# A change to a kernel

A Trainium2 kernel in raw Bass for eight cores. Each change is traced through the code before it is run; then its result is given, and at the end why.

## The inputs

From the reference program:

~~~python
kernel_name = 'mk_seq_preln_d1_jaxref_1024_cc2df4'
def setup_inputs(seed: int = 0):
    np.random.seed(seed)
    _w = jnp.asarray
    def _L0_attn_setup():
        import jax, jax.numpy as jnp
        import numpy as np
        N_EMBD = 1024
        N_HEAD = 16
        HEAD_SIZE = 64
        LN_EPS = 0.001
        key = jax.random.key(seed)
        ks = jax.random.split(key, 7)
        B, S, D, H, E = (4, 2048, N_EMBD, N_HEAD, HEAD_SIZE)
        x = jax.random.normal(ks[0], (B, S, D), dtype=jnp.float32)
        scale = 1.0 / np.sqrt(D)
        Wq = jax.random.normal(ks[1], (H, D, E), dtype=jnp.float32) * scale
        Wk = jax.random.normal(ks[2], (H, D, E), dtype=jnp.float32) * scale
        Wv = jax.random.normal(ks[3], (H, D, E), dtype=jnp.float32) * scale
        Wo = jax.random.normal(ks[4], (H * E, D), dtype=jnp.float32) * scale
        gamma = jnp.ones((D,), dtype=jnp.float32)
        beta = jnp.zeros((D,), dtype=jnp.float32)
        return {'x': x, 'Wq': Wq, 'Wk': Wk, 'Wv': Wv, 'Wo': Wo, 'gamma': gamma, 'beta': beta}
    _L0_attn_in = _L0_attn_setup()
    def _L0_ffn_setup():
        import jax, jax.numpy as jnp
        import numpy as np
        DIM = 1024
        HIDDEN = 3072
        SCALE = 1.0 / 127.0
        def _dequant(w_int, dtype):
            return w_int.astype(dtype) * jnp.asarray(SCALE, dtype)
        key = jax.random.key(seed)
        k_x, k_g, k_u, k_d = jax.random.split(key, 4)
        x = jax.random.normal(k_x, (4, 2048, DIM), dtype=jnp.float32)
        w_gate = jax.random.randint(k_g, (HIDDEN, DIM), -127, 128, dtype=jnp.int32)
        w_up = jax.random.randint(k_u, (HIDDEN, DIM), -127, 128, dtype=jnp.int32)
        w_down = jax.random.randint(k_d, (DIM, HIDDEN), -127, 128, dtype=jnp.int32)
        return {'x': x, 'w_gate': w_gate, 'w_up': w_up, 'w_down': w_down}
    _L0_ffn_in = _L0_ffn_setup()
    _d = {
        "L0_attn_x": _L0_attn_in["x"],
        "L0_attn_Wq": _L0_attn_in["Wq"],
        "L0_attn_Wk": _L0_attn_in["Wk"],
        "L0_attn_Wv": _L0_attn_in["Wv"],
        "L0_attn_Wo": _L0_attn_in["Wo"],
        "L0_attn_gamma": _L0_attn_in["gamma"],
        "L0_attn_beta": _L0_attn_in["beta"],
        "L0_ffn_w_gate": _L0_ffn_in["w_gate"],
        "L0_ffn_w_up": _L0_ffn_in["w_up"],
        "L0_ffn_w_down": _L0_ffn_in["w_down"],
    }
    _x0 = _d["L0_attn_x"]
    _d["L0_attn_x"] = jax.random.normal(jax.random.fold_in(jax.random.key(seed), 1), (16, 2048, 1024), dtype=_x0.dtype)
    del _x0
    return _d
~~~

## The kernel

This version passes the check below. Parts that the changes do not touch are left out, as marked.

~~~python
import numpy as np
import concourse.bass as bass
import concourse.mybir as mybir
from concourse.alu_op_type import AluOpType
from concourse.bass_utils import run_bass_kernel_spmd
from collections import namedtuple
from contextlib import ExitStack
F32 = mybir.dt.float32
BF16 = mybir.dt.bfloat16
I32 = mybir.dt.int32
ACT = mybir.ActivationFunctionType
AX = mybir.AxisListType
ALU = AluOpType
NCORE = 8
B_TOT = 16
SEQ = 2048
D = 1024
NHC = 24
NCH = 8
LN_EPS_PRE = 1e-5
LN_EPS_3 = 1e-3
QRING = 8
ARING = 16
NPB = 4
FILL = [(x[:-1], int(x[-1])) for x in """q4 q5 q6 q7 b0 k4 nq1 k5 b1 k6 b2 k7 b3 v4 nk1 v5 s1 v6 b4 v7 b5
t0 b6 t1 b7 t2 t3 w0 w1 q0 q1 w2 w3 q2 q3 k0 w4 w5 nq0 k1 k2 k3 w6 w7 v0 nk0 v1 v2 s0 v3""".split()]
TICKS = {"q": 8, "k": 8, "v": 8, "w": 8, "b": 1, "nq": 1, "nk": 1, "t": 4, "s": 1}
LN1_STAT = {("q", 3): (2, 0), ("k", 3): (2, 1), ("q", 5): (1, 2), ("k", 6): (1, 3)}
LN1_R = {("k", 0): (2, 0), ("w", 6): (2, 1), ("q", 6): (1, 2), ("k", 7): (1, 3)}
LN1_Z = {("w", 4): (2, 0), ("w", 7): (2, 1), ("q", 7): (1, 2), ("v", 4): (1, 3)}
LN3_A = {("q", 0): 0, ("q", 2): 1, ("nq", 0): 2, ("v", 0): 3}
LN3_R = {("q", 0): 0, ("q", 2): 1, ("nq", 0): 2, ("v", 0): 3}
LN3_X = {("q", 1): 0, ("q", 3): 1, ("k", 1): 2, ("v", 1): 3}
LN2_S0 = {("w", 2): 0, ("k", 0): 1, ("k", 2): 2, ("v", 2): 3}
LN2_S1 = {("w", 3): 0, ("w", 4): 1, ("k", 3): 2, ("s", 0): 3}
LN2_R = {("w", 3): 0, ("w", 4): 1, ("k", 3): 2, ("s", 0): 3}
LN2_Z = {("q", 2): 0, ("w", 5): 1, ("w", 6): 2, ("v", 3): 3}
TAIL = {0: "b0 b1", 1: "b2 b3 b4", 2: "b5 b6 b7", 3: "w0 w1", 6: "w2 w3", 9: "w4 w5", 12: "w6 w7"}
TAIL_DVE = {0: "b0 b1", 1: "b2 b3 b4", 2: "b5 b6 b7", 3: "w0 w1", 4: "a0", 6: "x0 w2 w3", 7: "s0 a1",
            9: "z0 x1 w4 w5", 10: "s1 a2", 12: "z1 x2 w6 w7", 13: "s2 a3", 15: "z2 x3", 16: "s3", 18: "z3"}
TAIL_ACT = {5: "f0", 8: "g0 f1", 11: "g1 f2", 14: "g2 f3", 17: "g3"}
SEMS = """d_cf d_gb d_cb d_ce d_xin d_xr0 d_xr1 d_xr2 d_x1s0 d_x1s1 d_x1s2 d_z2s d_wo d_zi0 d_zi1
d_wd0 d_wd1 d_wd2 d_xf0 d_xf1 d_xf2 d_o0 d_o1 d_o2 ex sc av mk anc sln inv fmm fed fea sq bnd st1
rln r1 zd st3 r3 xb vs vx st2 r2 z2d tmm tev gmm umm silu hm dmm oadd""".split()
Sems = namedtuple("Sems", SEMS)
# ... lines 46 to 49 left out
    def now(self, name):
        return self.get(name, 0)
def ntiles(g):
    return 4 * (g % 4) + 4
def width(g, tau):
    j = tau - 4 * (g % 4)
    return (512, 0) if j <= 0 else (512 - 128 * j, 128 * j)
def first_step(g):
    return sum(8 * ntiles(c) for c in range(g))
NSTEP = first_step(NCH)
NDUO = NSTEP // 2
TILE_OF = [(g, pr, tau) for g in range(NCH) for pr in range(8) for tau in range(ntiles(g))]
def chunk_of(g, kind, i):
    if kind in ("b", "w"):
        return g - 1
    if kind == "t":
        return g + 1
    if kind in ("q", "k", "v"):
        return g if i >= 4 else g + 1
    return g if i == 1 else g + 1
def here(g, kind, i):
    if kind == "t" and g == NCH - 1:
        return True
    return 0 <= chunk_of(g, kind, i) < NCH
def normed(g):
    return 1 <= g <= NCH
def named(text):
    return [(x[0], int(x[1:])) for x in text.split()]
def order(g):
    if g != NCH - 1:
        return FILL
    rest = [x for x in FILL if x[0] != "t"]
    at = {j: [("t", i)] for i, j in enumerate((("b", 5), ("w", 0), ("w", 2), ("w", 4)))}
    return [y for x in rest for y in [x] + at.get(x, [])]
def ticks(g, kind, i):
    return TICKS[kind] if here(g, kind, i) else min(2, TICKS[kind])
def portions(g):
    items = [(k, i, ticks(g, k, i)) for k, i in order(g)]
    if g < 0 or g >= NCH:
        return [[(k, i, 0, n) for k, i, n in items]]
    steps = [width(g, tau)[0] + 100 for _ in range(8) for tau in range(ntiles(g))]
    left, every = sum(n for _, _, n in items), sum(steps)
    out, at, pos = [], 0, 0
    for m in range(0, len(steps), 2):
        room = -(-left * (steps[m] + steps[m + 1]) // every)
        every -= steps[m] + steps[m + 1]
        duo = []
        while at < len(items) and room > 0:
            k, i, n = items[at]
            take = min(n - pos, room)
            duo.append((k, i, pos, pos + take))
            pos, room, left = pos + take, room - take, left - take
            if pos == n:
                at, pos = at + 1, 0
                if n == 1 and every > 0 and ntiles(g) > 4:
                    break
        out.append(duo)
    return out
PORTIONS = {g: portions(g) for g in range(-1, NCH + 1)}
def ended(g, m):
    return [(kind, i) for kind, i, lo, hi in PORTIONS[g][m] if hi == ticks(g, kind, i)]
def on_act(g, kind):
    return kind in ("q", "k", "v") and (g < 0 or g % 4 < 2 or (g % 4 == 2 and kind == "v"))
GROUPS = [(g, k, i) for g in range(-1, NCH + 1) for k, i in order(g) if here(g, k, i)]
GROUP_NO = {key: f + 1 for f, key in enumerate(GROUPS)}
EMPTIED = [(0, 0)]
for _g, _k, _i in GROUPS:
    _d, _a = EMPTIED[-1]
    EMPTIED.append((_d, _a + 1) if on_act(_g, _k) else (_d + 1, _a))
def kent(seq, c, p):
    if seq == 0:
        return c * 8 + p
    return ((0, 1, 8, 9, 16, 17, 24, 25), (2, 3, 4, 5, 6, 7, 10, 11),
            (12, 13, 14, 15, 18, 19, 20, 21), (22, 23, 26, 27, 28, 29, 30, 31))[c][p]
def vent(seq, t, half):
    if seq == 0:
        return half * 16 + t
    if half == 0:
        return t if t < 4 else t + 4
    return 4 + t if t < 4 else 16 + t
def seq_of(c, kind, i):
    return 16 * c + 8 * (i // 4) + (4 if kind == "k" else 0) + i % 4
def norm_no(c, kind, i):
    return 4 * c + 2 * i + (1 if kind == "nk" else 0)
NORMS = sorted(((norm_no(chunk_of(g, k, i), k, i), (g, k, i)) for g, k, i in GROUPS if k in ("nq", "nk")))
def build_program():
    nc = bass.Bass("TRN2", target_bir_lowering=False, dynamic_dma_scratch_size=8192)
    dx = nc.dram_tensor("x", [2 * SEQ, D], F32, kind="ExternalInput")
    dwq = nc.dram_tensor("wq", [8, 128, D], F32, kind="ExternalInput")
    dwk = nc.dram_tensor("wk", [8, 128, D], F32, kind="ExternalInput")
    dwv = nc.dram_tensor("wv", [8, 128, D], F32, kind="ExternalInput")
    dwo = nc.dram_tensor("wo", [8, 128, D], F32, kind="ExternalInput")
    dwg = nc.dram_tensor("wg", [NHC, 128, D], I32, kind="ExternalInput")
    dwu = nc.dram_tensor("wu", [NHC, 128, D], I32, kind="ExternalInput")
    dwd = nc.dram_tensor("wd", [NHC, 128, D], I32, kind="ExternalInput")
    dgb = nc.dram_tensor("gb", [128, 2 * D], F32, kind="ExternalInput")
    dcb = nc.dram_tensor("cb", [128, 1384], F32, kind="ExternalInput")
    dcf = nc.dram_tensor("cf", [128, 138], F32, kind="ExternalInput")
    dx1 = nc.dram_tensor("x1", [2 * SEQ, D], F32, kind="Internal")
    dz2 = nc.dram_tensor("z2", [2 * SEQ, D], BF16, kind="Internal")
    dout = nc.dram_tensor("o", [2 * SEQ, D], F32, kind="ExternalOutput")
    base = 8320
    def at(name, shape, dtype, offset):
        return nc.alloc_sbuf_tensor_at(name, shape, dtype, offset=base + offset)
# ... lines 154 to 163 left out
    bet = at("bet", [128, D], F32, 167936)
    xin = at("xin", [128, D], F32, 172032)
    zb = at("zb", [128, 4, D], BF16, 176128)
    xr = [at("xr%d" % i, [128, D], F32, 184320 + 4096 * i) for i in range(3)]
# ... lines 168 to 205 left out
    mv1 = [small[:, 18 + 2 * i:20 + 2 * i] for i in range(4)]
# ... lines 207 to 213 left out
    bns = [small[:, 82 + 12 * k:94 + 12 * k] for k in range(3)]
    def onesw(pr):
        return cb[:, 295 - pr:359 - pr]
    def esel(pr):
        return cb[:, 360 + 128 * pr:488 + 128 * pr]
    def qent(g, p):
        return (8 * g + p) % QRING
    def aent(g, p):
        return (8 * g + p) % ARING
    def xbuf(c, i):
        return (xin, xr[0], xr[1], xr[2])[i] if c == 0 else xin
    def rows(dram, c, i):
        t = 4 * c + i
        return dram[128 * t:128 * t + 128, :]
    with ExitStack() as stack:
        ent = stack.enter_context
        s01 = ent(nc.psum_tensor("s01", [128, 2, 512], F32))
        s23 = ent(nc.psum_tensor("s23", [128, 2, 512], F32))
        p4 = ent(nc.psum_tensor("p4", [128, 512], F32))
        p5 = ent(nc.psum_tensor("p5", [128, 512], F32))
        p6 = ent(nc.psum_tensor("p6", [128, 512], F32))
        p7 = ent(nc.psum_tensor("p7", [128, 512], F32))
        spair = [s01, s23]
        fbank = [p6, p7]
# ... lines 238 to 240 left out
        S = Sems(*[ent(nc.semaphore(name)) for name in SEMS])
        d_w = [ent(nc.semaphore("d_w%d" % i)) for i in range(24)]
        d_x0 = [ent(nc.semaphore("d_x0_%d" % i)) for i in range(4)]
# ... lines 244 to 269 left out
        def _(pe):
# ... lines 271 to 273 left out
            def emptied(f):
                if on_act(*GROUPS[f - 1][:2]):
                    pe.wait_ge(S.fea, EMPTIED[f][1])
                else:
                    pe.wait_ge(S.fed, EMPTIED[f][0])
            def all_emptied(f):
                pe.wait_ge(S.fed, EMPTIED[f][0])
                if EMPTIED[f][1]:
                    pe.wait_ge(S.fea, EMPTIED[f][1])
            def project(w_of, rhs_of, lo, hi, bank):
# ... lines 284 to 289 left out
                if hi == 8:
                    last.then_inc(S.fmm, 1)
            def fill(g, kind, i, lo, hi):
                if not here(g, kind, i):
                    return
                f = GROUP_NO[g, kind, i]
                if lo == 0 and f > 2:
                    emptied(f - 2)
                bank = fbank[f % 2]
                if kind in ("q", "k"):
                    w = wq if kind == "q" else wk
                    if lo == 0 and g <= 0 and chunk_of(g, kind, i) == 0:
                        pe.wait_ge(d_w[i + (8 if kind == "k" else 0)], 16)
                    if lo == 0 and (kind, i) == ("q", 0):
                        all_emptied(GROUP_NO[g, "t", 3])
# ... lines 305 to 340 left out
                elif kind == "t":
# ... lines 342 to 350 left out
                    if hi == 4:
                        last.then_inc(S.fmm, 1)
            def scores(step):
                g, pr, tau = TILE_OF[step]
                w, off = width(g, tau)
                if step == first_step(g):
                    all_emptied(GROUP_NO[g - 1, "v", 3])
                elif (pr, tau) == (4, 0):
                    all_emptied(GROUP_NO[g, "s", 1])
                if step >= 2:
                    pe.wait_ge(S.ex, step - 1)
                ke, qe, c = kent(g // 4, tau // 4, pr), qent(g, pr), 128 * (tau % 4)
                for h in range(2):
                    r = slice(64 * h, 64 * h + 64)
                    last = pe.matmul(spair[step % 2][:, h, 0:w], kb[r, ke, c:c + 128],
                                     qb[r, qe, off:off + w], start=True, stop=True,
                                     tile_position=(64 * h, 0), skip_group_check=True)
                last.then_inc(S.sc, 1)
            def values(t):
                g, pr, tau = TILE_OF[t]
                w, off = width(g, tau)
                pe.wait_ge(S.ex, t + 1)
                if tau >= 4 * (g % 4):
                    pe.wait_ge(S.mk, n("mk"))
                if (pr, tau) == (4, 4 * (g % 4)):
                    all_emptied(GROUP_NO[g, "v", 7])
                if tau == 0:
                    if t > 0:
                        pe.wait_ge(S.anc, 8 * g + pr)
                    if pr == 0 and g > 0:
                        pe.wait_ge(S.inv, g)
                end = tau == ntiles(g) - 1
                ve = vent(g // 4, tau, pr // 4)
                for h in range(2):
                    r = slice(64 * h, 64 * h + 64)
                    hc = 128 * (pr % 4) + 64 * h
                    pe.matmul(p4[r, off:off + w], vb[:, ve, hc:hc + 64], pb[t % NPB][:, h, 0:w],
                              start=(tau == 0), stop=end, tile_position=(0, 64 * h),
                              skip_group_check=True)
                for h in range(2):
                    r = slice(64 * h, 64 * h + 64)
                    last = pe.matmul(p5[r, off:off + w], onesw(pr), pb[t % NPB][:, h, 0:w],
                                     start=(pr == 0 and tau == 0), stop=(pr == 7 and end),
                                     tile_position=(0, 64 * h), skip_group_check=True)
                last.then_inc(S.av, 1)
            for kind, i, lo, hi in PORTIONS[-1][0]:
                fill(-1, kind, i, lo, hi)
            for g in range(NCH):
                for m, portion in enumerate(PORTIONS[g]):
                    step = first_step(g) + 2 * m
                    scores(step)
                    scores(step + 1)
                    if step >= 2:
                        values(step - 2)
                        values(step - 1)
                    for kind, i, lo, hi in portion:
                        fill(g, kind, i, lo, hi)
            for t in range(NSTEP - 2, NSTEP):
                values(t)
            def turn(c, i):
                pe.wait_ge(d_zi[i % 2], n("zi%d" % (i % 2), 16))
                if n("turn") > 2:
                    pe.wait_ge(S.tev, n.now("turn") - 2)
                elif n.now("turn") == 1:
                    all_emptied(len(GROUPS))
                tb = fbank[i % 2][:].bitcast(BF16)
                for dc in range(8):
                    last = pe.transpose(tb[:, 128 * dc:128 * dc + 128],
                                        zi[i % 2][:, 128 * dc:128 * dc + 128], ident)
                last.then_inc(S.tmm, 1)
# ... lines 421 to 459 left out
        def _(v):
            n = Tally()
            v.wait_ge(S.d_cf, 16)
            def norm_stats(src, parts, half):
                st = v.bn_stats(parts[:, 6 * half:6 * half + 6], src[:, 512 * half:512 * half + 512])
                if half == 1:
                    st.then_inc(S.bnd, 1)
                    n("bnd")
            def norm_sums(parts, mv, done):
                v.wait_ge(S.bnd, n.now("bnd"))
                v.bn_aggr(mv, parts).then_inc(done, 1)
            def stats1(c, i):
                t = 4 * c + i
                if c == 0:
                    v.wait_ge(d_x0[i], 16)
                else:
                    v.wait_ge(S.d_xin, 16 * (t - 3))
                if t > 0:
                    v.wait_ge(S.st1, t)
                for half in range(2):
                    norm_stats(xbuf(c, i), bns[0], half)
                norm_sums(bns[0], mv1[t % 4], S.st1)
            def z_of(c, i):
                t = 4 * c + i
                v.wait_ge(S.r1, t + 1)
                if c > 0:
                    v.wait_ge(S.fmm, GROUP_NO[c - 2, "t", i])
                v.tensor_scalar(zb[:, i, :], xbuf(c, i)[:], mv1[t % 4][:, 0:1], r1s[t % 16],
                                ALU.subtract, ALU.mult).then_inc(S.zd, 1)
            def evac(g, kind, i):
                f = GROUP_NO[g, kind, i]
                c = chunk_of(g, kind, i)
                bank = fbank[f % 2]
                v.wait_ge(S.fmm, f)
                if kind == "q":
                    v.tensor_copy(qb[:, qent(c, i), :], bank[:]).then_inc(S.fed, 1)
                elif kind == "k":
                    v.tensor_copy(kb[:, kent(c // 4, c % 4, i), :], bank[:]).then_inc(S.fed, 1)
                elif kind == "v":
                    half, t = divmod(i, 4)
# ... lines 500 to 546 left out
            def ln3_a(t):
                if t == 0:
                    v.wait_ge(S.d_gb, 32)
                v.wait_ge(S.st3, t + 1)
                v.scalar_tensor_tensor(yb[:], yb[:], mv3[t % 2][:, 0:1], gam[:], ALU.subtract,
                                       ALU.mult).then_inc(S.vx, 1)
                n("vx")
            def ln3_x(t):
                v.wait_ge(S.r3, t + 1)
                v.wait_ge(S.xb, t + 1)
                v.wait_ge(S.vx, n.now("vx"))
                v.scalar_tensor_tensor(xr[t % 3][:], yb[:], r3s[t % 2], xr[t % 3][:], ALU.mult,
                                       ALU.add).then_inc(S.vx, 1)
                n("vx")
            def ln2_s(t, half):
                if half == 0:
                    v.wait_ge(S.vx, 2 * (t + 1))
                    if t > 0:
                        v.wait_ge(S.st2, t)
                norm_stats(xr[t % 3], bns[2], half)
                if half == 1:
                    norm_sums(bns[2], mv2[t % 2], S.st2)
            def ln2_z(t):
                v.wait_ge(S.r2, t + 1)
                if t > 0:
                    v.wait_ge(S.d_z2s, 16 * t)
                v.tensor_scalar(z2b[:], xr[t % 3][:], mv2[t % 2][:, 0:1], r2s[t % 2],
                                ALU.subtract, ALU.mult).then_inc(S.z2d, 1)
            def after(g, kind, i):
                key = (kind, i)
                if here(g, kind, i) and not on_act(g, kind):
                    evac(g, kind, i)
                if normed(g):
                    if key in LN3_A:
                        ln3_a(4 * (g - 1) + LN3_A[key])
                    if key in LN3_X:
                        ln3_x(4 * (g - 1) + LN3_X[key])
                    if key in LN2_S0:
                        ln2_s(4 * (g - 1) + LN2_S0[key], 0)
                    if key in LN2_S1:
                        ln2_s(4 * (g - 1) + LN2_S1[key], 1)
                    if key in LN2_Z:
                        ln2_z(4 * (g - 1) + LN2_Z[key])
                if key in LN1_STAT:
                    d, j = LN1_STAT[key]
                    if 1 <= g + d < NCH:
                        stats1(g + d, j)
                if key in LN1_Z:
                    d, j = LN1_Z[key]
                    if 1 <= g + d < NCH:
                        z_of(g + d, j)
            stats1(0, 0)
            for i in range(1, 4):
                stats1(0, i)
                z_of(0, i - 1)
            z_of(0, 3)
            for kind, i in ended(-1, 0):
                after(-1, kind, i)
            v.wait_ge(S.d_cb, 16)
            for m in range(NDUO + 2):
                if m >= 2:
                    t = 2 * m - 3
# ... lines 609 to 621 left out
                    g = TILE_OF[2 * m][0]
                    for kind, i in ended(g, m - first_step(g) // 2):
                        after(g, kind, i)
            def tail(kind, i):
                t = 4 * (NCH - 1) + i
                if kind in ("b", "w"):
                    evac(NCH, kind, i)
                elif kind == "a":
                    ln3_a(t)
                elif kind == "x":
                    ln3_x(t)
                elif kind == "s":
                    ln2_s(t, 0)
                    ln2_s(t, 1)
                elif kind == "z":
                    ln2_z(t)
# ... lines 638 to 658 left out
        def _(a):
# ... lines 660 to 663 left out
            def rsqrt(out, var, tmp, eps, done):
                a.activation(tmp, var, ACT.Ln, bias=eps, scale=1.0).then_inc(S.rln, 1)
                a.wait_ge(S.rln, n("rln"))
                a.activation(out, tmp, ACT.Exp, scale=-0.5).then_inc(done, 1)
            def r1_of(c, i):
                t = 4 * c + i
                a.wait_ge(S.st1, t + 1)
                rsqrt(r1s[t % 16], mv1[t % 4][:, 1:2], lnt[0][t % 2], eps1, S.r1)
            def r3_of(t):
                a.wait_ge(S.st3, t + 1)
                rsqrt(r3s[t % 2], mv3[t % 2][:, 1:2], lnt[1][t % 2], eps3, S.r3)
            def r2_of(t):
                a.wait_ge(S.st2, t + 1)
                rsqrt(r2s[t % 2], mv2[t % 2][:, 1:2], lnt[2][t % 2], eps1, S.r2)
            def evac(g, kind, i):
                f = GROUP_NO[g, kind, i]
                bank = fbank[f % 2]
                a.wait_ge(S.fmm, f)
                c = chunk_of(g, kind, i)
                if kind == "q":
                    out = qb[:, qent(c, i), :]
                elif kind == "k":
                    out = kb[:, kent(c // 4, c % 4, i), :]
                else:
                    half, t = divmod(i, 4)
                    out = vb[:, vent(c // 4, 4 * (c % 4) + t, half), :]
                a.activation(out, bank[:], ACT.Copy).then_inc(S.fea, 1)
            def after(g, kind, i):
                key = (kind, i)
                if here(g, kind, i) and on_act(g, kind):
                    evac(g, kind, i)
                if normed(g) and key in LN3_R:
                    r3_of(4 * (g - 1) + LN3_R[key])
                if normed(g) and key in LN2_R:
                    r2_of(4 * (g - 1) + LN2_R[key])
                if key in LN1_R:
                    d, j = LN1_R[key]
                    if 1 <= g + d < NCH:
                        r1_of(g + d, j)
            for i in range(4):
                r1_of(0, i)
            for kind, i in ended(-1, 0):
                after(-1, kind, i)
            for m in range(NDUO + 2):
                t = 2 * m - 3
                if m >= 2 and TILE_OF[t][1:] == (7, ntiles(TILE_OF[t][0]) - 1):
                    g = TILE_OF[t][0]
# ... lines 711 to 730 left out
                    g = TILE_OF[2 * m][0]
                    for kind, i in ended(g, m - first_step(g) // 2):
                        after(g, kind, i)
            def turned(c, i):
                a.wait_ge(S.tmm, n("turn"))
                a.activation(z2t[c % 2][:, :, 128 * i:128 * i + 128],
                             fbank[i % 2][:].bitcast(BF16).rearrange("p (d t) -> p d t", d=8),
                             ACT.Copy).then_inc(S.tev, 1)
# ... lines 739 to 756 left out
        def _(g_):
# ... lines 758 to 761 left out
            for half in range(2):
# ... lines 763 to 766 left out
                for i in range(4):
                    g_.dma_start(wv[:, half, 2 * i:2 * i + 2, :].rearrange("p a b -> p (a b)"),
                                 dwv[4 * half + i, :, :]).then_inc(d_w[16 + 4 * half + i], 16)
            g_.dma_start(cb[:, 360:1384], dcb[:, 360:1384]).then_inc(S.d_ce, 16)
            for i in range(8):
                g_.dma_start(wo[:, i, :], dwo[i, :, :]).then_inc(S.d_wo, 16)
            def after(g, kind, i):
                if here(g, kind, i) and kind in ("q", "k"):
                    j = seq_of(chunk_of(g, kind, i), kind, i)
                    if j >= 4:
                        g_.wait_ge(S.fmm, GROUP_NO[NORMS[j // 4 - 1][1]])
                    f = GROUP_NO[g, kind, i]
                    if on_act(g, kind):
                        g_.wait_ge(S.fea, EMPTIED[f][1])
                    else:
                        g_.wait_ge(S.fed, EMPTIED[f][0])
                    c = chunk_of(g, kind, i)
                    src = qb[:, qent(c, i), :] if kind == "q" else kb[:, kent(c // 4, c % 4, i), :]
                    g_.tensor_tensor(sqb[:, i % 4, :], src, src, ALU.mult).then_inc(S.sq, 1)
                if normed(g) and kind == "w" and i % 2:
                    t = 4 * (g - 1) + i // 2
                    if t == 0:
                        g_.wait_ge(S.d_gb, 32)
                    g_.wait_ge(S.fed, EMPTIED[GROUP_NO[g, kind, i]][0])
                    g_.tensor_tensor(xr[t % 3][:], xr[t % 3][:], bet[:], ALU.add).then_inc(S.xb, 1)
            def ffn_weight(b):
                if b < 48:
                    src = dwu if b % 2 else dwg
                    g_.dma_start(fw[b][:], src[b // 2, :, :]).then_inc(d_w[b // 2], 16)
                else:
                    g_.dma_start(fw[b][:], dwd[b - 48, :, :]).then_inc(d_wd[(b - 48) // 8], 16)
            FREES = {("q", 7): (12, 16), ("k", 7): (16, 20), ("v", 7): (20, 28)}
            for g in range(-1, NCH):
# ... lines 800 to 827 left out
        def _(y):
# ... lines 829 to 832 left out
            def load_x(t):
                y.wait_ge(S.zd, 1 if t == 4 else t)
                if t < 4 * NCH:
                    y.dma_start(xin[:], rows(dx, 0, t)).then_inc(S.d_xin, 16)
            def load_xr(t):
                if t < 4 * NCH:
                    y.dma_start(xr[t % 3][:], rows(dx, 0, t)).then_inc(d_xr[t % 3], 16)
# ... lines 840 to 845 left out
            def load_zi(u):
                if u < 4 * NCH:
                    y.dma_start(zi[u % 2][:], rows(dz2, 0, u)).then_inc(d_zi[u % 2], 16)
            def store_x1(t):
                y.wait_ge(S.vx, 2 * (t + 1))
                y.dma_start(rows(dx1, 0, t), xr[t % 3][:]).then_inc(d_x1s[t % 3], 16)
            def store_z2(t):
                y.wait_ge(S.z2d, t + 1)
                y.dma_start(rows(dz2, 0, t), z2b[:]).then_inc(S.d_z2s, 16)
                y.wait_ge(d_x1s[t % 3], 16 * (t // 3 + 1))
                load_xr(t + 3)
            for g in range(-1, NCH):
                if g == NCH - 1:
                    y.wait_ge(S.zd, 4 * NCH)
                    y.wait_ge(S.d_z2s, 16 * 4)
                    load_zi(0)
                    load_zi(1)
                for m in range(len(PORTIONS[g])):
                    for key in ended(g, m):
                        if g == NCH - 1 and key in (("t", 0), ("t", 1)):
                            y.wait_ge(S.fmm, GROUP_NO[(g,) + key])
                            load_zi(2 + key[1])
                        if normed(g) and key in LN3_X:
                            store_x1(4 * (g - 1) + LN3_X[key])
                        if normed(g) and key in LN2_Z:
                            store_z2(4 * (g - 1) + LN2_Z[key])
                        if key in LN1_Z:
                            d, j = LN1_Z[key]
                            if 1 <= g + d < NCH:
                                load_x(4 * (g + d) + j + 1)
            def load_xf(u):
                if u < 4 * NCH:
                    y.dma_start(xr[u % 3][:], rows(dx1, 0, u)).then_inc(d_xf[u % 3], 16)
            for i in range(2, 4):
                y.wait_ge(S.fmm, GROUP_NO[NCH - 1, "t", i])
                load_zi(2 + i)
            for i in range(4):
# ... lines 883 to 899 left out
_NC_CACHE = [None]
# ... lines 901 to 912 left out
    bet = np.asarray(inputs["L0_attn_beta"], dtype=np.float32)
# ... lines 914 to 957 left out
~~~

## The check

Each version is built for the chip and then run in the instruction-level simulator with its race detector on. The run must end, and the outputs must be finite and agree with the reference within bounds. A version can fail by a data race, a semaphore race, a deadlock, NaN or inf, wrong values, a read of memory that it has not written, or a refusal by the build. The simulator fills memory that was never written with NaN and refuses most reads of bytes that still belong to an earlier tile.

## Change 1, to the kernel above

~~~diff
--- before.py
+++ after.py
@@ -22,24 +22,16 @@
 QRING = 8
 ARING = 16
 NPB = 4
+XDMA = 0
 FILL = [(x[:-1], int(x[-1])) for x in """q4 q5 q6 q7 b0 k4 nq1 k5 b1 k6 b2 k7 b3 v4 nk1 v5 s1 v6 b4 v7 b5
 t0 b6 t1 b7 t2 t3 w0 w1 q0 q1 w2 w3 q2 q3 k0 w4 w5 nq0 k1 k2 k3 w6 w7 v0 nk0 v1 v2 s0 v3""".split()]
 TICKS = {"q": 8, "k": 8, "v": 8, "w": 8, "b": 1, "nq": 1, "nk": 1, "t": 4, "s": 1}
-LN1_STAT = {("q", 3): (2, 0), ("k", 3): (2, 1), ("q", 5): (1, 2), ("k", 6): (1, 3)}
-LN1_R = {("k", 0): (2, 0), ("w", 6): (2, 1), ("q", 6): (1, 2), ("k", 7): (1, 3)}
-LN1_Z = {("w", 4): (2, 0), ("w", 7): (2, 1), ("q", 7): (1, 2), ("v", 4): (1, 3)}
-LN3_A = {("q", 0): 0, ("q", 2): 1, ("nq", 0): 2, ("v", 0): 3}
-LN3_R = {("q", 0): 0, ("q", 2): 1, ("nq", 0): 2, ("v", 0): 3}
-LN3_X = {("q", 1): 0, ("q", 3): 1, ("k", 1): 2, ("v", 1): 3}
-LN2_S0 = {("w", 2): 0, ("k", 0): 1, ("k", 2): 2, ("v", 2): 3}
-LN2_S1 = {("w", 3): 0, ("w", 4): 1, ("k", 3): 2, ("s", 0): 3}
-LN2_R = {("w", 3): 0, ("w", 4): 1, ("k", 3): 2, ("s", 0): 3}
-LN2_Z = {("q", 2): 0, ("w", 5): 1, ("w", 6): 2, ("v", 3): 3}
+PIECE = {"t": 0.7, "u": 0.9, "o": 0.8, "a": 1.35, "x": 1.3, "e": 0.7, "f": 0.9, "z": 0.8}
 TAIL = {0: "b0 b1", 1: "b2 b3 b4", 2: "b5 b6 b7", 3: "w0 w1", 6: "w2 w3", 9: "w4 w5", 12: "w6 w7"}
 TAIL_DVE = {0: "b0 b1", 1: "b2 b3 b4", 2: "b5 b6 b7", 3: "w0 w1", 4: "a0", 6: "x0 w2 w3", 7: "s0 a1",
             9: "z0 x1 w4 w5", 10: "s1 a2", 12: "z1 x2 w6 w7", 13: "s2 a3", 15: "z2 x3", 16: "s3", 18: "z3"}
 TAIL_ACT = {5: "f0", 8: "g0 f1", 11: "g1 f2", 14: "g2 f3", 17: "g3"}
-SEMS = """d_cf d_gb d_cb d_ce d_xin d_xr0 d_xr1 d_xr2 d_x1s0 d_x1s1 d_x1s2 d_z2s d_wo d_zi0 d_zi1
+SEMS = """d_cf d_gb d_cb d_ce d_xin d_xr0 d_xr1 d_xr2 d_x1s0 d_x1s1 d_x1s2 d_z2s d_xb d_wo d_zi0 d_zi1
 d_wd0 d_wd1 d_wd2 d_xf0 d_xf1 d_xf2 d_o0 d_o1 d_o2 ex sc av mk anc sln inv fmm fed fea sq bnd st1
 rln r1 zd st3 r3 xb vs vx st2 r2 z2d tmm tev gmm umm silu hm dmm oadd""".split()
 Sems = namedtuple("Sems", SEMS)
@@ -81,41 +73,156 @@
     rest = [x for x in FILL if x[0] != "t"]
     at = {j: [("t", i)] for i, j in enumerate((("b", 5), ("w", 0), ("w", 2), ("w", 4)))}
     return [y for x in rest for y in [x] + at.get(x, [])]
-def ticks(g, kind, i):
-    return TICKS[kind] if here(g, kind, i) else min(2, TICKS[kind])
-def portions(g):
-    items = [(k, i, ticks(g, k, i)) for k, i in order(g)]
-    if g < 0 or g >= NCH:
-        return [[(k, i, 0, n) for k, i, n in items]]
-    steps = [width(g, tau)[0] + 100 for _ in range(8) for tau in range(ntiles(g))]
-    left, every = sum(n for _, _, n in items), sum(steps)
-    out, at, pos = [], 0, 0
-    for m in range(0, len(steps), 2):
-        room = -(-left * (steps[m] + steps[m + 1]) // every)
-        every -= steps[m] + steps[m + 1]
-        duo = []
-        while at < len(items) and room > 0:
-            k, i, n = items[at]
-            take = min(n - pos, room)
-            duo.append((k, i, pos, pos + take))
-            pos, room, left = pos + take, room - take, left - take
-            if pos == n:
-                at, pos = at + 1, 0
-                if n == 1 and every > 0 and ntiles(g) > 4:
-                    break
-        out.append(duo)
-    return out
-PORTIONS = {g: portions(g) for g in range(-1, NCH + 1)}
+def fixed(g, m):
+    s = TILE_OF[first_step(g) + 2 * m:first_step(g) + 2 * m + 2]
+    w = sum(width(g, tau)[0] for _, _, tau in s)
+    return 3 * w / 2400 + 0.24, 2 * w / 960 + 0.1
+def rooms(g, total):
+    duos = [fixed(g, m) for m in range(4 * ntiles(g))]
+    base = [max(0.0, a - p) / 0.2133 for p, a in duos]
+    if g == NCH - 1:
+        base[-6:] = [0.0] * 6
+    if sum(base) >= total:
+        return [b * total / sum(base) for b in base]
+    return [b + (total - sum(base)) * (p + 0.5) / sum(q + 0.5 for q, _ in duos)
+            for b, (p, _) in zip(base, duos)]
+def deal():
+    out, bank, prior, ends = {}, {}, {}, []
+    held, since, at_work = [None, None], [0, 0], [None]
+    def begin(key):
+        b = min((b for b in (0, 1) if b != at_work[0]), key=lambda b: since[b])
+        bank[key], prior[key], held[b] = b, held[b], key
+        return b
+    def end(key):
+        ends.append(key)
+        since[bank[key]] = len(ends)
+    for g in range(-1, NCH + 1):
+        items = [(k, i) for k, i in order(g) if here(g, k, i)]
+        if g < 0 or g == NCH:
+            for k, i in items:
+                begin((g, k, i))
+                end((g, k, i))
+            out[g] = [[(k, i, 0, TICKS[k]) for k, i in items]]
+            continue
+        room = rooms(g, sum(TICKS[k] for k, _ in items))
+        longs, shorts, pos, todo, out[g] = [], [], 0, 0.0, []
+        for k, i in items:
+            if TICKS[k] == 1:
+                shorts.append((k, i, 0 if k == "b" else len(longs)))
+            else:
+                longs.append((k, i))
+        through = 0
+        for m in range(len(room)):
+            todo = min(todo, 3.0) + room[m]
+            duo, fresh, last = [], 99, sum(room[m + 1:]) < 0.5
+            while through < len(longs) and (todo >= 0.99 or last):
+                if longs[through] == ("w", 0) and pos == 0 and any(x[0] == "b" for x in shorts):
+                    other = [x for x in longs[through:] if x[0] != "w"]
+                    longs.remove(other[0])
+                    longs.insert(through, other[0])
+                k, i = longs[through]
+                if pos == 0:
+                    at_work[0] = begin((g, k, i))
+                take = min(TICKS[k] - pos, TICKS[k] if last else int(todo + 0.01))
+                duo.append((k, i, pos, pos + take))
+                pos, todo, fresh = pos + take, todo - take, fresh + take
+                if pos == TICKS[k]:
+                    end((g, k, i))
+                    through, pos, at_work[0], fresh = through + 1, 0, None, 0
+            for _ in range(2 if ntiles(g) == 4 or last else 1):
+                ready = [x for x in shorts if x[2] <= through and (x[0] != "b" or m >= (1 if ntiles(g) == 4 else 2))]
+                if ready and (pos == 0 or fresh >= 4 or ntiles(g) == 4 or last):
+                    x = min(ready, key=lambda x: (x[0] == "b", x[2]))
+                    shorts.remove(x)
+                    begin((g, x[0], x[1]))
+                    end((g, x[0], x[1]))
+                    duo.append((x[0], x[1], 0, 1))
+                    todo -= 1
+            out[g].append(duo)
+        assert through == len(longs) and not shorts, (g, through, shorts)
+    return out, bank, prior, ends
+PORTIONS, BANK, PRIOR, GROUPS = deal()
 def ended(g, m):
-    return [(kind, i) for kind, i, lo, hi in PORTIONS[g][m] if hi == ticks(g, kind, i)]
+    return [(kind, i) for kind, i, lo, hi in PORTIONS[g][m] if hi == TICKS[kind]]
 def on_act(g, kind):
     return kind in ("q", "k", "v") and (g < 0 or g % 4 < 2 or (g % 4 == 2 and kind == "v"))
-GROUPS = [(g, k, i) for g in range(-1, NCH + 1) for k, i in order(g) if here(g, k, i)]
 GROUP_NO = {key: f + 1 for f, key in enumerate(GROUPS)}
 EMPTIED = [(0, 0)]
 for _g, _k, _i in GROUPS:
     _d, _a = EMPTIED[-1]
     EMPTIED.append((_d, _a + 1) if on_act(_g, _k) else (_d + 1, _a))
+def plan_norms():
+    begun, over = {}, {}
+    for g in range(NCH):
+        for m, portion in enumerate(PORTIONS[g]):
+            for kind, i, lo, hi in portion:
+                begun.setdefault((g, kind, i), first_step(g) // 2 + m)
+                over[g, kind, i] = first_step(g) // 2 + m
+    pieces, roots = [[] for _ in range(NDUO)], [[] for _ in range(NDUO)]
+    firsts = list(range(5, 4 * NCH))
+    seconds = list(range(4 * (NCH - 1)))
+    stage, ready = {}, {}
+    load = 1
+    spare = 0.0
+    for duo in range(NDUO):
+        g = TILE_OF[2 * duo][0]
+        m = duo - first_step(g) // 2
+        light = ntiles(g) == 4
+        p, a = fixed(g, m)
+        p += 0.2133 * sum(hi - lo for _, _, lo, hi in PORTIONS[g][m])
+        spare = min(spare, 0.3) + max(p, a)
+        for t in (2 * duo - 2, 2 * duo - 1):
+            if t >= 0 and TILE_OF[t][2] >= 4 * (TILE_OF[t][0] % 4):
+                spare -= 0.4
+        if m % (ntiles(g) // 2) == 1 % (ntiles(g) // 2):
+            spare -= 0.7
+        for kind, i in ended(g, m):
+            if not on_act(g, kind):
+                spare -= {"w": 1.7, "nk": 1.5, "s": 0.2}.get(kind, 0.7)
+        lag = 0 if light else 1
+        moved = True
+        while moved:
+            moved = False
+            jobs = []
+            for t in seconds[:2]:
+                c, i = divmod(t, 4)
+                e = over[c + 1, "w", 2 * i + 1]
+                name = "axefz"[stage.get(("n", t), 0)]
+                when = max(ready.get(("n", t), 0), e if name == "a" else 0)
+                due = over[c + 1, "w", 2 * i + 2] - 1 if i < 3 and name in "ax" else NDUO - 3
+                jobs.append((name, t, when, due))
+            if firsts:
+                t = firsts[0]
+                c, i = divmod(t, 4)
+                name = "tuo"[stage.get(("m", t), 0)]
+                when = max(ready.get(("m", t), 0), load)
+                if c >= 2:
+                    when = max(when, over[c - 2, "t", i] + (0 if name == "o" else -2))
+                jobs.append((name, t, when, begun[c - 1, "t", i] - (2 if name == "o" else 4)))
+            for name, t, when, due in sorted(jobs, key=lambda j: j[3]):
+                if when > duo or (spare < 0.6 * PIECE[name] and due > duo):
+                    continue
+                spare -= PIECE[name]
+                pieces[duo].append((name, t))
+                chain = "m" if name in "tuo" else "n"
+                stage[chain, t] = stage.get((chain, t), 0) + 1
+                if name == "a":
+                    e = min(max(over[t // 4 + 1, "w", 2 * (t % 4) + 1] + lag, duo), NDUO - 1)
+                    roots[e].append(("a", t))
+                    ready[chain, t] = e + 1
+                elif name in "uf":
+                    e = min(duo + lag, NDUO - 1)
+                    roots[e].append((name, t))
+                    ready[chain, t] = e + 1 if e < NDUO - 1 else e
+                elif name == "o":
+                    firsts.pop(0)
+                    load = duo + (2 if light else 3)
+                elif name == "z":
+                    seconds.remove(t)
+                moved = True
+                break
+    assert not firsts and not seconds, (firsts, seconds)
+    return pieces, roots
 def kent(seq, c, p):
     if seq == 0:
         return c * 8 + p
@@ -131,6 +238,7 @@
     return 16 * c + 8 * (i // 4) + (4 if kind == "k" else 0) + i % 4
 def norm_no(c, kind, i):
     return 4 * c + 2 * i + (1 if kind == "nk" else 0)
+PIECES, ROOTS = plan_norms()
 NORMS = sorted(((norm_no(chunk_of(g, k, i), k, i), (g, k, i)) for g, k, i in GROUPS if k in ("nq", "nk")))
 def build_program():
     nc = bass.Bass("TRN2", target_bir_lowering=False, dynamic_dma_scratch_size=8192)
@@ -292,10 +400,9 @@
             def fill(g, kind, i, lo, hi):
                 if not here(g, kind, i):
                     return
-                f = GROUP_NO[g, kind, i]
-                if lo == 0 and f > 2:
-                    emptied(f - 2)
-                bank = fbank[f % 2]
+                if lo == 0 and PRIOR[g, kind, i]:
+                    emptied(GROUP_NO[PRIOR[g, kind, i]])
+                bank = fbank[BANK[g, kind, i]]
                 if kind in ("q", "k"):
                     w = wq if kind == "q" else wk
                     if lo == 0 and g <= 0 and chunk_of(g, kind, i) == 0:
@@ -354,7 +461,7 @@
                 g, pr, tau = TILE_OF[step]
                 w, off = width(g, tau)
                 if step == first_step(g):
-                    all_emptied(GROUP_NO[g - 1, "v", 3])
+                    all_emptied(max(GROUP_NO[g - 1, "v", 3], GROUP_NO[g - 1, "s", 0]))
                 elif (pr, tau) == (4, 0):
                     all_emptied(GROUP_NO[g, "s", 1])
                 if step >= 2:
@@ -373,7 +480,7 @@
                 if tau >= 4 * (g % 4):
                     pe.wait_ge(S.mk, n("mk"))
                 if (pr, tau) == (4, 4 * (g % 4)):
-                    all_emptied(GROUP_NO[g, "v", 7])
+                    all_emptied(max(GROUP_NO[g, "v", 7], GROUP_NO[g, "k", 7]))
                 if tau == 0:
                     if t > 0:
                         pe.wait_ge(S.anc, 8 * g + pr)
@@ -400,11 +507,11 @@
                     step = first_step(g) + 2 * m
                     scores(step)
                     scores(step + 1)
+                    for kind, i, lo, hi in portion:
+                        fill(g, kind, i, lo, hi)
                     if step >= 2:
                         values(step - 2)
                         values(step - 1)
-                    for kind, i, lo, hi in portion:
-                        fill(g, kind, i, lo, hi)
             for t in range(NSTEP - 2, NSTEP):
                 values(t)
             def turn(c, i):
@@ -468,17 +575,18 @@
             def norm_sums(parts, mv, done):
                 v.wait_ge(S.bnd, n.now("bnd"))
                 v.bn_aggr(mv, parts).then_inc(done, 1)
-            def stats1(c, i):
+            def stats1(c, i, half):
                 t = 4 * c + i
-                if c == 0:
-                    v.wait_ge(d_x0[i], 16)
-                else:
-                    v.wait_ge(S.d_xin, 16 * (t - 3))
-                if t > 0:
-                    v.wait_ge(S.st1, t)
-                for half in range(2):
-                    norm_stats(xbuf(c, i), bns[0], half)
-                norm_sums(bns[0], mv1[t % 4], S.st1)
+                if half == 0:
+                    if c == 0:
+                        v.wait_ge(d_x0[i], 16)
+                    else:
+                        v.wait_ge(S.d_xin, 16 * (t - 3))
+                    if t > 0:
+                        v.wait_ge(S.st1, t)
+                norm_stats(xbuf(c, i), bns[0], half)
+                if half == 1:
+                    norm_sums(bns[0], mv1[t % 4], S.st1)
             def z_of(c, i):
                 t = 4 * c + i
                 v.wait_ge(S.r1, t + 1)
@@ -489,7 +597,7 @@
             def evac(g, kind, i):
                 f = GROUP_NO[g, kind, i]
                 c = chunk_of(g, kind, i)
-                bank = fbank[f % 2]
+                bank = fbank[BANK[g, kind, i]]
                 v.wait_ge(S.fmm, f)
                 if kind == "q":
                     v.tensor_copy(qb[:, qent(c, i), :], bank[:]).then_inc(S.fed, 1)
@@ -553,7 +661,10 @@
                 n("vx")
             def ln3_x(t):
                 v.wait_ge(S.r3, t + 1)
-                v.wait_ge(S.xb, t + 1)
+                if t < XDMA:
+                    v.wait_ge(S.d_xb, 16 * (t + 1))
+                else:
+                    v.wait_ge(S.xb, t + 1 - XDMA)
                 v.wait_ge(S.vx, n.now("vx"))
                 v.scalar_tensor_tensor(xr[t % 3][:], yb[:], r3s[t % 2], xr[t % 3][:], ALU.mult,
                                        ALU.add).then_inc(S.vx, 1)
@@ -573,35 +684,35 @@
                 v.tensor_scalar(z2b[:], xr[t % 3][:], mv2[t % 2][:, 0:1], r2s[t % 2],
                                 ALU.subtract, ALU.mult).then_inc(S.z2d, 1)
             def after(g, kind, i):
-                key = (kind, i)
-                if here(g, kind, i) and not on_act(g, kind):
+                if not on_act(g, kind):
                     evac(g, kind, i)
-                if normed(g):
-                    if key in LN3_A:
-                        ln3_a(4 * (g - 1) + LN3_A[key])
-                    if key in LN3_X:
-                        ln3_x(4 * (g - 1) + LN3_X[key])
-                    if key in LN2_S0:
-                        ln2_s(4 * (g - 1) + LN2_S0[key], 0)
-                    if key in LN2_S1:
-                        ln2_s(4 * (g - 1) + LN2_S1[key], 1)
-                    if key in LN2_Z:
-                        ln2_z(4 * (g - 1) + LN2_Z[key])
-                if key in LN1_STAT:
-                    d, j = LN1_STAT[key]
-                    if 1 <= g + d < NCH:
-                        stats1(g + d, j)
-                if key in LN1_Z:
-                    d, j = LN1_Z[key]
-                    if 1 <= g + d < NCH:
-                        z_of(g + d, j)
-            stats1(0, 0)
-            for i in range(1, 4):
-                stats1(0, i)
-                z_of(0, i - 1)
+            def piece(name, t):
+                c, i = divmod(t, 4)
+                if name in ("t", "u"):
+                    stats1(c, i, 0 if name == "t" else 1)
+                elif name == "o":
+                    z_of(c, i)
+                elif name == "a":
+                    ln3_a(t)
+                elif name == "x":
+                    ln3_x(t)
+                elif name in ("e", "f"):
+                    ln2_s(t, 0 if name == "e" else 1)
+                elif name == "z":
+                    ln2_z(t)
+            for i in range(4):
+                stats1(0, i, 0)
+                stats1(0, i, 1)
+                if i > 0:
+                    z_of(0, i - 1)
             z_of(0, 3)
             for kind, i in ended(-1, 0):
                 after(-1, kind, i)
+                if (kind, i) == ("v", 0):
+                    stats1(1, 0, 0)
+                    stats1(1, 0, 1)
+                elif (kind, i) == ("v", 2):
+                    z_of(1, 0)
             v.wait_ge(S.d_cb, 16)
             for m in range(NDUO + 2):
                 if m >= 2:
@@ -622,6 +733,8 @@
                     g = TILE_OF[2 * m][0]
                     for kind, i in ended(g, m - first_step(g) // 2):
                         after(g, kind, i)
+                    for name, t in PIECES[m]:
+                        piece(name, t)
             def tail(kind, i):
                 t = 4 * (NCH - 1) + i
                 if kind in ("b", "w"):
@@ -677,7 +790,7 @@
                 rsqrt(r2s[t % 2], mv2[t % 2][:, 1:2], lnt[2][t % 2], eps1, S.r2)
             def evac(g, kind, i):
                 f = GROUP_NO[g, kind, i]
-                bank = fbank[f % 2]
+                bank = fbank[BANK[g, kind, i]]
                 a.wait_ge(S.fmm, f)
                 c = chunk_of(g, kind, i)
                 if kind == "q":
@@ -689,21 +802,21 @@
                     out = vb[:, vent(c // 4, 4 * (c % 4) + t, half), :]
                 a.activation(out, bank[:], ACT.Copy).then_inc(S.fea, 1)
             def after(g, kind, i):
-                key = (kind, i)
-                if here(g, kind, i) and on_act(g, kind):
+                if on_act(g, kind):
                     evac(g, kind, i)
-                if normed(g) and key in LN3_R:
-                    r3_of(4 * (g - 1) + LN3_R[key])
-                if normed(g) and key in LN2_R:
-                    r2_of(4 * (g - 1) + LN2_R[key])
-                if key in LN1_R:
-                    d, j = LN1_R[key]
-                    if 1 <= g + d < NCH:
-                        r1_of(g + d, j)
+            def root(name, t):
+                if name == "a":
+                    r3_of(t)
+                elif name == "f":
+                    r2_of(t)
+                else:
+                    r1_of(t // 4, t % 4)
             for i in range(4):
                 r1_of(0, i)
             for kind, i in ended(-1, 0):
                 after(-1, kind, i)
+                if (kind, i) == ("v", 1):
+                    r1_of(1, 0)
             for m in range(NDUO + 2):
                 t = 2 * m - 3
                 if m >= 2 and TILE_OF[t][1:] == (7, ntiles(TILE_OF[t][0]) - 1):
@@ -731,6 +844,8 @@
                     g = TILE_OF[2 * m][0]
                     for kind, i in ended(g, m - first_step(g) // 2):
                         after(g, kind, i)
+                    for name, t in ROOTS[m]:
+                        root(name, t)
             def turned(c, i):
                 a.wait_ge(S.tmm, n("turn"))
                 a.activation(z2t[c % 2][:, :, 128 * i:128 * i + 128],
@@ -771,7 +886,7 @@
             for i in range(8):
                 g_.dma_start(wo[:, i, :], dwo[i, :, :]).then_inc(S.d_wo, 16)
             def after(g, kind, i):
-                if here(g, kind, i) and kind in ("q", "k"):
+                if kind in ("q", "k"):
                     j = seq_of(chunk_of(g, kind, i), kind, i)
                     if j >= 4:
                         g_.wait_ge(S.fmm, GROUP_NO[NORMS[j // 4 - 1][1]])
@@ -783,12 +898,15 @@
                     c = chunk_of(g, kind, i)
                     src = qb[:, qent(c, i), :] if kind == "q" else kb[:, kent(c // 4, c % 4, i), :]
                     g_.tensor_tensor(sqb[:, i % 4, :], src, src, ALU.mult).then_inc(S.sq, 1)
-                if normed(g) and kind == "w" and i % 2:
+                if kind == "w" and i % 2:
                     t = 4 * (g - 1) + i // 2
                     if t == 0:
                         g_.wait_ge(S.d_gb, 32)
                     g_.wait_ge(S.fed, EMPTIED[GROUP_NO[g, kind, i]][0])
-                    g_.tensor_tensor(xr[t % 3][:], xr[t % 3][:], bet[:], ALU.add).then_inc(S.xb, 1)
+                    if t < XDMA:
+                        g_.dma_start(xr[t % 3][:], bet[:], accum_op=ALU.add).then_inc(S.d_xb, 16)
+                    else:
+                        g_.tensor_tensor(xr[t % 3][:], xr[t % 3][:], bet[:], ALU.add).then_inc(S.xb, 1)
             def ffn_weight(b):
                 if b < 48:
                     src = dwu if b % 2 else dwg
@@ -854,7 +972,8 @@
                 y.dma_start(rows(dz2, 0, t), z2b[:]).then_inc(S.d_z2s, 16)
                 y.wait_ge(d_x1s[t % 3], 16 * (t // 3 + 1))
                 load_xr(t + 3)
-            for g in range(-1, NCH):
+            load_x(5)
+            for g in range(NCH):
                 if g == NCH - 1:
                     y.wait_ge(S.zd, 4 * NCH)
                     y.wait_ge(S.d_z2s, 16 * 4)
@@ -865,14 +984,13 @@
                         if g == NCH - 1 and key in (("t", 0), ("t", 1)):
                             y.wait_ge(S.fmm, GROUP_NO[(g,) + key])
                             load_zi(2 + key[1])
-                        if normed(g) and key in LN3_X:
-                            store_x1(4 * (g - 1) + LN3_X[key])
-                        if normed(g) and key in LN2_Z:
-                            store_z2(4 * (g - 1) + LN2_Z[key])
-                        if key in LN1_Z:
-                            d, j = LN1_Z[key]
-                            if 1 <= g + d < NCH:
-                                load_x(4 * (g + d) + j + 1)
+                    for name, t in PIECES[first_step(g) // 2 + m]:
+                        if name == "x":
+                            store_x1(t)
+                        elif name == "z":
+                            store_z2(t)
+                        elif name == "o":
+                            load_x(t + 1)
             def load_xf(u):
                 if u < 4 * NCH:
                     y.dma_start(xr[u % 3][:], rows(dx1, 0, u)).then_inc(d_xf[u % 3], 16)
~~~

### Trace

1. Diff hunk by hunk.
 - `XDMA = 0`, `PIECE`: constants. The `LN1_*`/`LN2_*`/`LN3_*` tables go. Semaphore `d_xb` is new.
 - `ticks`/`portions` give way to `fixed`, `rooms`, `deal`, which produce `PORTIONS`, `BANK`, `PRIOR`, `GROUPS`.
 - `plan_norms` produces `PIECES` and `ROOTS` per duo.
 - PE: `fill` uses `BANK`/`PRIOR` for p6/p7; two `all_emptied` thresholds become a max; fills move before `values`.
 - DVE: `stats1` is split in halves; `bank` comes from `BANK`; `ln3_x` chooses `xb` or `d_xb`; `after` only evacuates; `PIECES[m]` run after the evacuations; tile (1,0) is done in the prologue.
 - ACT: `ROOTS[m]` run after the evacuations; `r1_of(1, 0)` moves to the prologue.
 - Pool: the branch on `XDMA`. SP: `load_x(5)` and stores/loads driven by `PIECES`.

2. Can p6/p7 be overwritten before evacuation? `begin` records `prior[key] = held[b]`, and `fill` does `emptied(GROUP_NO[PRIOR[...]])` at `lo == 0`. A short group begun inside a long one excludes `at_work[0]`. `ends` follows the order of portions, which is PE issue order, and the Trainium skill's TensorE page says MATMULs start and complete in program order, so `fmm` counts agree with `GROUP_NO`. Both evacuators walk the same order. The bank rotation is sound.

3. Is `d_xb` waited on without an increment? With `XDMA = 0`, `t < XDMA` is never true on DVE or Pool; `xb` is waited at `t + 1 - 0`. Same counts as before.

4. Prologue for tile 4. DVE runs `stats1(1, 0, ...)` after ("v",0), ACT runs `r1_of(1, 0)` after ("v",1), and DVE runs `z_of(1, 0)` after ("v",2), waiting `S.r1 >= 5`. The v groups of g=-1 are evacuated by ACT, so nothing between those points makes ACT wait on that z. SP `load_x(5)` then waits `zd >= 5`, which this z gives. The call for tile 4 is in lines left out. No cycle appears here.

5. The new plan must put each z before the transpose that reads it. The shortest chunk is g=0: `ntiles(0) = 4`, 32 steps, 16 duos. Its "t" groups have chunk 1, so they read tiles 4 to 7 from `zb[:, 0..3, :]`. First `deal` for g=0.
 - Groups here: q4-7, k4-7, v4-7, t0-3, then q0-3, k0-3, v0-3: 96 + 16 + 96 = 208 ticks; shorts nq1, nk1, s1, nq0, nk0, s0: 6. Total 214.
 - Even duo: widths 512+384 = 896, p = 1.36, a = 1.967, base 2.844. Odd duo: 256+128 = 384, p = 0.72, a = 0.9, base 0.844. Sum of base 29.5.
 - The remaining 184.5 is spread over 8 × (1.86 + 1.22) = 24.64, 7.488 each. Rooms: even 16.77, odd 9.98; a pair 26.75.

6. Hand run of `deal`, todo after each duo:
 - 0: q4, q5; 0.77. 1: q6, 2 of q7; 0.75.
 - 2: 6 of q7, k4, 3 of k5, then nq1 (position 5, through 5); -0.48.
 - 3: 5 of k5, 4 of k6; 0.50. 4: 4 of k6, k7, 5 of v4; 0.27.
 - 5: 3 of v4, 7 of v5, nk1; -0.75. 6: 1 of v5, v6, 7 of v7, s1; -0.98.
 - 7: 1 of v7, t0, t1; about 0 (107 ticks spent, half of 214).
 - 8: todo 16.77: t2, t3, q0.
 So t3 both begins and ends in duo 8. Rounding that left t1 to duo 8 would give todo near 20.8, and t3 would still begin and end in duo 8.

7. Now `plan_norms` for tiles 5, 6, 7, `load = 1` at the start, `light` true, `lag = 0`.
 - Tile 5: "t" and "u" cannot be placed before duo 1. Spare there is about 0.3 + 0.72 + 2.13 - 0.8 - 0.7 = 1.65, enough for both. Root at e = 1, `ready = 2`. "o" in duo 2, so `load = 2 + 2 = 4`.
 - Tile 6: "t", "u" at 4, root 4, "o" at 5, `load = 7`.
 - Tile 7: "t", "u" at 7. Their due is 8 - 4 = 4, so spare cannot hold them back. Root at 7, `ready[chain, t] = 8`. "o" at duo 8.
 These are the earliest places the rules permit; lack of spare could only delay them. The due of "o" is 8 - 2 = 6, but `if when > duo` refuses it before 8. The only assertion is that `firsts` and `seconds` are empty, so a missed due is not refused.

8. Does "o" of tile 7 in duo 8 still come in time? PE in duo 8: `scores(16)`, `scores(17)`, then fills t2, t3, q0. DVE at m=8 runs

 `for kind, i in ended(g, m - first_step(g) // 2): after(g, kind, i)`

 and only then `for name, t in PIECES[m]: piece(name, t)`. `ended(0, 8)` holds ("t",2), ("t",3) and ("q",0). `on_act(0, "t")` is false, so DVE calls `evac(0, "t", 3)`, which does `v.wait_ge(S.fmm, f)` with t3's group number. That increment is attached to t3's last transpose at `hi == 4`. The z that t3 needs is `z_of(1, 3)`, increment number 8 of `S.zd`, standing behind this wait on the same DVE queue.

9. Does t3 on PE wait for `zd`? Lines 342 to 350 are left out. t3 must consume `zb[:, 3, :]` of tile 7, whose only writer is `z_of(1, 3)`, and the only completion that write signals is `zd`. With the wait, PE stands at `zd >= 8`, DVE stands at t3's `fmm`, and neither can proceed. Without it, t3 would read the old rows, with `z_of` later ordered by nothing on PE's side that supplies the data. A working transpose needs the wait, so the cycle is the expected outcome.

10. Could anything else release either side? `z_of` is called on DVE only, in program order, and `ROOTS[7]` has already given r1. `S.fmm` comes only from PE, whose groups are in order. PE's own wait for t2 is satisfied: tile 6 had "o" in duo 5. The knot is t3 alone, and it does not depend on timing.

11. Remaining places. "b" fills begin at m >= 1 or 2, after the previous chunk's last `values` in duo 0, so moving fills ahead of `values` does not cut them off. `bns[0]` and `bns[2]` are separate, so interleaved halves keep their statistics apart.

12. Ranking: the cycle in duo 8 of g=0 is fixed by the static plan and comes early, before any output is stored. Both queues are expected to stop there: PE at t3 waiting for tile 7's z, and DVE waiting for t3's `fmm` with that z behind it. The forecast is a deadlock; the one unseen line is the `zd` wait on PE.

Verdict before the run: it deadlocks (chance of passing: 5 in 100).

### Result

The version deadlocked.

~~~text
DeadlockException: Deadlock detected!
simulate(): machine quiescent with 5 timeline(s) still parked — deadlock:
  Core 0: PE waits for DVE, DVE waits for PE.
  Core 0: PE is stuck at I-985 (EventSemaphore, just before kernel.py:456): zd (Sem140) is 7 and must be >= 8. DVE I-16719 (TensorScalarPtr, kernel.py:595) would add 1, but comes 16 instructions after I-16703, where DVE is stuck; 24 more instructions would add to it.
  Core 0: DVE is stuck at I-16703 (EventSemaphore, just before kernel.py:612): fmm (Sem132) is 37 and must be >= 38. PE I-993 (Matmult, kernel.py:456) would add 1, but comes 8 instructions after I-985, where PE is stuck; 366 more instructions would add to it.
  Core 0: PL is stuck at I-22994 (EventSemaphore, just before kernel.py:900): fea (Sem134) is 24 and must be >= 25. ACT I-19808 (Activation, kernel.py:803) would add 1, but comes 1 instruction after I-19807, where ACT is stuck; 99 more instructions would add to it.
  Core 0: ACT is stuck at I-19807 (EventSemaphore, just before kernel.py:803): fmm (Sem132) is 37 and must be >= 39. PE I-993 (Matmult, kernel.py:456) would add 1, but comes 8 instructions after I-985, where PE is stuck; 366 more instructions would add to it.
  Core 0: SP is stuck at I-23495 (EventSemaphore, just before kernel.py:954): zd (Sem140) is 7 and must be >= 8. DVE I-16719 (TensorScalarPtr, kernel.py:595) would add 1, but comes 16 instructions after I-16703, where DVE is stuck; 24 more instructions would add to it.
~~~

## Trying a fix

Steps 8 and 9 found it: PE waits for zd 8 before t3 (fmm 38); DVE's evac waits for fmm 38, ahead of z_of(1, 3). The plan never enforces its dues; g=4's w2 likewise ends with w1, before a and x. Both orders need repair.

~~~diff
--- before.py
+++ after.py
@@ -112,5 +112,5 @@
             else:
                 longs.append((k, i))
-        through = 0
+        through, free = 0, 0
         for m in range(len(room)):
             todo = min(todo, 3.0) + room[m]
@@ -122,11 +122,23 @@
                     longs.insert(through, other[0])
                 k, i = longs[through]
+                if k == "w" and i in (2, 4, 6) and pos == 0 and m < free - 1:
+                    other = [x for x in longs[through:] if x[0] in ("q" if i == 2 else "qkv")]
+                    if other:
+                        longs.remove(other[0])
+                        longs.insert(through, other[0])
+                        k, i = other[0]
                 if pos == 0:
                     at_work[0] = begin((g, k, i))
                 take = min(TICKS[k] - pos, TICKS[k] if last else int(todo + 0.01))
+                if k == "w" and i in (2, 4, 6) and m < free and not last:
+                    take = min(take, TICKS[k] - 1 - pos)
+                    if take == 0:
+                        break
                 duo.append((k, i, pos, pos + take))
                 pos, todo, fresh = pos + take, todo - take, fresh + take
                 if pos == TICKS[k]:
                     end((g, k, i))
+                    if k == "w" and i % 2:
+                        free = m + (2 if ntiles(g) == 4 else 3)
                     through, pos, at_work[0], fresh = through + 1, 0, None, 0
             for _ in range(2 if ntiles(g) == 4 or last else 1):
@@ -190,5 +202,7 @@
                 name = "axefz"[stage.get(("n", t), 0)]
                 when = max(ready.get(("n", t), 0), e if name == "a" else 0)
-                due = over[c + 1, "w", 2 * i + 2] - 1 if i < 3 and name in "ax" else NDUO - 3
+                u, half, gap = {"a": (t + 1, 0, 2), "x": (t + 1, 0, 1),
+                                "z": (t + 2, 1, 1)}.get(name, (t + 2, 1, 4))
+                due = min(NDUO - 3, over.get((u // 4 + 1, "w", 2 * (u % 4) + half), NDUO) - gap)
                 jobs.append((name, t, when, due))
             if firsts:
@@ -732,8 +746,12 @@
                 if m < NDUO:
                     g = TILE_OF[2 * m][0]
+                    early = [x for x in PIECES[m] if x[0] == "o" and x[1] < 8]
+                    for name, t in early:
+                        piece(name, t)
                     for kind, i in ended(g, m - first_step(g) // 2):
                         after(g, kind, i)
                     for name, t in PIECES[m]:
-                        piece(name, t)
+                        if (name, t) not in early:
+                            piece(name, t)
             def tail(kind, i):
                 t = 4 * (NCH - 1) + i
~~~

Tile 7's z needs only r1 from duo 7, so placing it before duo 8's evacuations lets t3 run. Holding each even w until the previous tile's a and x fit, with matching dues, likely removes a later stop at the single yb buffer. The moved groups alter bank sequences, Pool's k0-to-nq0 wait and the end of g=7, where the assertion might fire. Left-out waits keep this near even. Chance of passing: 57 in 100.

The patched version deadlocked.

~~~text
DeadlockException: Deadlock detected!
simulate(): machine quiescent with 5 timeline(s) still parked — deadlock:
  Core 0: PE waits for DVE, DVE waits for PE.
  Core 0: PE is stuck at I-985 (EventSemaphore, just before kernel.py:470): zd (Sem140) is 7 and must be >= 8. DVE I-16719 (TensorScalarPtr, kernel.py:609) would add 1, but comes 16 instructions after I-16703, where DVE is stuck; 24 more instructions would add to it.
  Core 0: DVE is stuck at I-16703 (EventSemaphore, just before kernel.py:626): fmm (Sem132) is 37 and must be >= 38. PE I-993 (Matmult, kernel.py:470) would add 1, but comes 8 instructions after I-985, where PE is stuck; 366 more instructions would add to it.
[cut]
~~~

### A second try, on top of the first

The first try's cause was incomplete and its patch fell short. The numbers are unchanged (zd 7 against 8, fmm 37 against 38) and z_of still stands 16 instructions behind the wait: tile 7's "o" was never in duo 8. By hand, duo 5 has spare min(0.05 or more, capped at 0.3) + 0.72 + 11 × 0.2133, less 0.8, 0.7 and nk1's 1.5, about 0.37. That is under 0.6 × 0.8 for tile 6's "o", whose due is 8 - 2 = 6, so it goes to duo 6. Then load = 8, tile 7's "t" and "u" go to 8 and "o" to 9, after t3's evacuation. The due line of plan_norms ignores the tiles queued behind a tile. A repair can make earlier tiles due sooner. The message is cut after DVE.

~~~diff
--- before.py
+++ after.py
@@ -213,5 +213,5 @@
                 if c >= 2:
                     when = max(when, over[c - 2, "t", i] + (0 if name == "o" else -2))
-                jobs.append((name, t, when, begun[c - 1, "t", i] - (2 if name == "o" else 4)))
+                jobs.append((name, t, when, begun[c - 1, "t", i] - (2 if name == "o" else 4) - 5 * (3 - i)))
             for name, t, when, due in sorted(jobs, key=lambda j: j[3]):
                 if when > duo or (spare < 0.6 * PIECE[name] and due > duo):
~~~

Tile 6's "o" becomes due at duo 1 and is taken at 5, so load is 7, tile 7's statistics and root go to duo 7, and its "o" to duo 8, where the first patch places it before the evacuations. Tiles forced earlier use spare that the second normalisation shared; its own dues now guard that. The held w groups, Pool's waits for nq0 of the later chunks and the ends of the later chunks have not yet been reached by any run. Chance of passing: 55 in 100.

The patched version passed the check.

The pass bears out forcing tile 6's "o" early, together with placing "o" before the evacuations; the patched version was not run on a chip. It cures the fault, giving up some freedom in placing pieces and w groups. The hunks that hold back even w groups and set the dues of the second normalisation rest on left-out lines, and no run tested them alone. "never enforces its dues" is false: a due overrides spare. "only r1 from duo 7" was then duo 8. A missed due still lacks an assertion.

## Why change 1 failed

The rule comes from code and message: a queue cannot pass its own wait, so a z must stand ahead of the evacuation of the transpose that reads it. The original kernel ran `z_of(1, 3)` after ("v", 4), before the t groups. A chip would hang too: by the skill page VectorE is strict FIFO and MATMULs stay in program order.

The trace in hindsight. Step 8 decided it, with the right pair of waits.
Step 7, ""o" at 5, `load = 7`": in the failing version these are 6 and 8, so its ""t", "u" at 7" and ""o" at duo 8" become 8 and 9; step 8 repeats that 8. Its remark that lack of spare could only delay kept the conclusion sound.
Step 10, "tile 6 had "o" in duo 5": duo 6. "`ROOTS[7]` has already given r1": the root is in `ROOTS[8]`, behind ACT's stuck wait for q0. In the patched version steps 7 and 10 have the right duos.
Step 6, "todo near 20.8": `min(todo, 3.0)` limits duo 8 to 19.77.
Step 9 inferred the left-out PE wait, which the message confirms; step 4 rested on left-out load lines.
Step 11 left the gaps between w groups unchecked. By hand, w1 and w2 of g=4 both end in duo 8, before x can follow; no failing run reached that place.
Step 1, "`r1_of(1, 0)` moves to the prologue": the old kernel already ran it there, after ("k", 0) in the loop over `ended(-1, 0)`; only its place in that loop changed.

To carry over. When a static planner replaces a fixed table of placements, run it by hand with its spare budget, the shortest chunk first, and check that no producer stands on its queue behind a wait for the consumer that needs it. A due date that only orders jobs and relaxes a budget, and is never asserted, guarantees nothing.
